# A change to a kernel

A Trainium2 kernel in raw Bass. Each change is traced through the code before it is run; then its result is given, and at the end why.

## The inputs

From the reference program:

~~~python
kernel_name = 'mk_adj_resnorm_d1_adj_r2_607cfe'
_drawn_inputs = setup_inputs
def setup_inputs(seed: int=0):
    np.random.seed(seed)
    _w = jnp.asarray
    def _rec_inputs():
        import jax
        import jax.numpy as jnp
        _gk = jax.random.key(seed)
        x = -0.0002928 + 1 * jax.random.normal(jax.random.fold_in(_gk, 1), (16, 512, 256), jnp.float32)
        _a = jax.random.bernoulli(jax.random.fold_in(_gk, 2), 0.0078125, (16, 512, 512))
        _a = jnp.logical_or(_a, jnp.eye(512, dtype=bool))
        adj = _a.astype(jnp.int32)
        return (x, adj)
    x, adj = _rec_inputs()
    def _L0_gnn_setup():
        import jax, jax.numpy as jnp
        import numpy as np
        B, N, D = (8, 512, 256)
        NH = 8
        DK = D // NH
        key = jax.random.key(seed)
        ks = jax.random.split(key, 6)
        x = jax.random.normal(ks[0], (B, N, D), dtype=jnp.float32)
        adj = jax.random.randint(ks[1], (B, N, N), 0, 2, dtype=jnp.int32)
        adj = jnp.maximum(adj, jnp.eye(N, dtype=jnp.int32)[None])
        s = 1.0 / np.sqrt(D)
        Wq = jax.random.normal(ks[2], (D, D), dtype=jnp.float32) * s
        Wk = jax.random.normal(ks[3], (D, D), dtype=jnp.float32) * s
        Wv = jax.random.normal(ks[4], (D, D), dtype=jnp.float32) * s
        Wo = jax.random.normal(ks[5], (D, D), dtype=jnp.float32) * s
        return {'x': x, 'adj': adj, 'Wq': Wq, 'Wk': Wk, 'Wv': Wv, 'Wo': Wo}
    _L0_gnn_all = _L0_gnn_setup()
    _L0_gnn_in = {k: v for k, v in _L0_gnn_all.items() if k in ('Wq', 'Wk', 'Wv', 'Wo')}
    del _L0_gnn_all
    return {'x': x, 'adj': adj, 'L0_gnn_Wq': _L0_gnn_in['Wq'], 'L0_gnn_Wk': _L0_gnn_in['Wk'], 'L0_gnn_Wv': _L0_gnn_in['Wv'], 'L0_gnn_Wo': _L0_gnn_in['Wo']}
def setup_inputs(seed=0):
    import zlib
    import numpy as np
    out = dict(_drawn_inputs(seed))
    spreads = {}
    factors = {}
    for name, (base, spread) in spreads.items():
        noise = np.random.default_rng([zlib.crc32(name.encode()), seed]).standard_normal(out[name].shape)
        drawn = base * np.exp(spread * noise) if base else spread * noise
        out[name] = jnp.asarray(drawn.astype(out[name].dtype))
    for name, factor in factors.items():
        out[name] = (out[name] * factor).astype(out[name].dtype)
    return out
~~~

## The kernel

This version passes the check below.

~~~python
from contextlib import ExitStack
import concourse.bass as bass
from concourse import mybir
F32 = mybir.dt.float32
F32R = mybir.dt.float32r
BF16 = mybir.dt.bfloat16
I32 = mybir.dt.int32
ALU = mybir.AluOpType
ACT = mybir.ActivationFunctionType
B, N, D, H = 16, 512, 256, 8
DK = D // H
P = 128
NT = N // P
KT = D // P
HG = P // DK
G = H // HG
TILES = H * NT
ROWS = 3 * DK
SCALE = 1.0 / float(DK) ** 0.5
MASKED = -1.0e30
EPS = 1e-5
PACKS = 6 * 16
QUADS = TILES // HG
SLOTS = 4
SEEDED = (0, 1, 2, 3, 4, 5)
AHEAD = 2
ST_BANKS = 3
WARM_UP = 20
FIRST, LAST = -3, B
LEAD = 8
class Batch:
    def __init__(self, off):
        self.off = off
    def plus(self, n):
        return Batch(self.off + n)
    @property
    def parity(self):
        return self.off % 2
    @property
    def exists(self):
        return 0 <= self.off < B
    def count(self, per_batch, k):
        return self.off * per_batch + k
    def count_of_parity(self, per_batch, k):
        return (self.off // 2) * per_batch + k
    @property
    def index(self):
        return self.off
def place(n):
    return n // (NT * HG), n // HG % NT, n % HG
def tile_at(b, n):
    return b.plus(n // TILES), n % TILES
def timed(table, b):
    def held_back(line):
        return table is not EXTRA and line[1] == "qk" and line[2] >= 2 and line[-1] == 2
    if b.off == -2:
        return [line for line in table if not held_back(line)]
    if b.off == -1:
        early = [(-1,) + line[1:] for line in table if (line[1], line[-1]) in EARLY]
        back = [(2 * line[2] - 4,) + line[1:-1] + (1,) for line in table if held_back(line)]
        return sorted(early + back + [line for line in table if (line[1], line[-1]) not in EARLY],
                      key=lambda line: line[0])
    return table
def wait(eng, sem, value):
    if value > 0:
        eng.wait_ge(sem, value)
def wait_apart(eng, sem, value, passed):
    if value > 0:
        eng.wait_ge(sem, value).then_inc(passed, 1)
def run_periods(eng, period):
    for b in range(FIRST, LAST + 1):
        period(Batch(b))
EARLY = (("x_t", 2), ("mask_t", 1), ("v", 1))
SYNC_JOBS = [("x", 1, 2), ("max", 1, 0), ("pack", 1, 1), ("adj", 1, 2), ("max", 0, 1), ("pack", 0, 2), ("x", 0, 3),
             ("store", 0, -1), ("residual", 0, 0), ("adj", 0, 3)]
EXTRA = [(0, "den", 1, 0, -1), (1, "pv", 0, 0, 0), (1, "max_t", 1, 0, 0), (1, "x_t", 0, 0, 2), (2, "pv", 0, 1, 0),
         (3, "mask_t", 0, 0, 1), (4, "out", 0, 0, -1), (7, "out", 0, 1, -1), (8, "out", 1, 0, -1),
         (8, "out", 1, 1, -1), (9, "x_t", 1, 0, 2), (10, "pv", 0, 2, 0), (10, "pv", 0, 3, 0), (11, "qk", 0, 0, 2),
         (12, "qk", 0, 1, 2), (13, "qk", 1, 0, 2), (14, "qk", 1, 1, 2), (15, "mask_t", 1, 0, 1), (16, "pv", 1, 0, 0),
         (17, "den", 0, 0, 0), (17, "max_t", 0, 0, 1), (17, "pv", 1, 1, 0), (19, "v", 0, 0, 1), (20, "v", 0, 1, 1),
         (22, "v", 1, 0, 1), (23, "v", 1, 1, 1), (24, "pv", 1, 2, 0), (24, "pv", 1, 3, 0), (26, "qk", 2, 0, 2),
         (27, "qk", 2, 1, 2), (28, "qk", 3, 0, 2), (30, "qk", 3, 1, 2)]
SHORT = [(job, part, rel) for _, job, part, piece, rel in EXTRA if job != "pv" and piece == 0]
SCALAR_EXTRA = [(1, "max_t", 1, 0), (2, "x_t", 0, 2), (4, "mask_t", 0, 1), (4, "mask_t", 1, 1), (9, "x_t", 1, 2),
                (11, "evac", 0, 0), (12, "qk", 0, 2), (14, "qk", 1, 2), (16, "mask_t", 2, 1), (16, "mask_t", 3, 1),
                (17, "max_t", 0, 1), (19, "rows", 0, -1), (20, "v", 0, 1), (23, "rows", 1, -1), (23, "rows", 2, -1),
                (24, "v", 1, 1), (28, "rows", 3, -1), (28, "qk", 2, 2), (31, "qk", 3, 2), (31, "evac", 1, 0)]
GPSIMD_EXTRA = [(0, "attn", 1, -1), (13, "rstd", 0, -1), (15, "attn", 0, 0)]
VECTOR_EXTRA = [(0, "turn", 1, -1), (1, "invert", 1, -1), (1, "spread", 1, -1), (2, "x_t", 0, 2), (7, "mask", 0, 2),
                (8, "out", 0, -1), (8, "stats", 0, -1), (9, "out", 1, -1), (9, "x_t", 1, 2), (10, "stats", 1, -1),
                (12, "mask", 1, 2), (13, "qk", 0, 2), (14, "mean", 0, -1), (15, "qk", 1, 2), (15, "shift", 0, -1),
                (17, "turn", 0, 0), (17, "invert", 0, 0), (19, "spread", 0, 0), (23, "mask", 2, 2),
                (28, "mask", 3, 2), (30, "qk", 2, 2), (31, "qk", 3, 2)]
def graph_attention(nc, x, adj, wq, wk, wv, wo, out):
    with ExitStack() as ctx:
        def sb(name, shape, dt):
            return ctx.enter_context(nc.sbuf_tensor(name, shape, dt))
        def psum(name):
            return ctx.enter_context(nc.psum_tensor(name, [P, 512], F32))
        def sem(name):
            return ctx.enter_context(nc.semaphore(name))
        w_o = sb("w_o", [P, KT, D], F32)
        w_hi = {n: sb(f"w_hi_{n}", [P, KT, D], F32R) for n in "qkv"}
        w_lo = {n: sb(f"w_lo_{n}", [P, KT, D], F32R) for n in "qkv"}
        ident = sb("ident", [P, P], F32)
        ident_bf = sb("ident_bf", [P, P], BF16)
        ones = sb("ones", [P, DK], F32)
        minus_half = sb("minus_half", [P, NT], F32)
        x_in = sb("x_in", [P, NT // 2, D], F32)
        adj_in = sb("adj_in", [P, NT // 2, N], I32)
        y = sb("y", [P, NT, D], F32)
        mask = [sb(f"mask{p}", [P, NT, N], BF16) for p in range(2)]
        mask_t = [sb(f"mask_t{p}", [P, NT, N], BF16) for p in range(2)]
        x_hi = [sb(f"x_hi{p}", [P, KT, N], F32R) for p in range(2)]
        x_lo = [sb(f"x_lo{p}", [P, KT, N], F32R) for p in range(2)]
        hi = [sb(f"hi_{n}{g}", [P, N], F32R) for g in range(G) for n in "qk"]
        lo = [sb(f"lo_{n}{g}", [P, N], F32R) for g in range(G) for n in "qk"]
        q_pack = [sb(f"q_pack{p}", [P, H, N], F32R) for p in range(2)]
        k_pack = [sb(f"k_pack{p}", [P, H, N], F32R) for p in range(2)]
        v_sb = [sb(f"v_sb{p}", [P, NT, D], F32) for p in range(2)]
        row_max = [sb(f"row_max{p}", [P, NT, H], F32) for p in range(2)]
        probs_t = sb("probs_t", [P, SLOTS, HG, N], F32)
        probs_sum = [sb(f"probs_sum{g}", [P, HG, N], F32) for g in range(G)]
        den_t = sb("den_t", [P, N], F32)
        inv_t = sb("inv_t", [P, N], F32)
        inv_den = sb("inv_den", [P, N // DK], F32)
        attn_t = [sb(f"attn_t{g}", [P, N], F32) for g in range(G)]
        stats = sb("stats", [P, NT, 6], F32)
        mean_var = sb("mean_var", [P, NT, 2], F32)
        var_eps = sb("var_eps", [P, NT], F32)
        rstd = sb("rstd", [P, NT], F32)
        shift = sb("shift", [P, NT], F32)
        ps_s = [psum(f"ps_s{i}") for i in range(2)]
        ps_st = [psum(f"ps_st{i}") for i in range(ST_BANKS)]
        ps_pv = psum("ps_pv")
        ps_short = [psum(f"ps_short{i}") for i in range(2)]
        w_loaded = {n: sem(f"w_{n}_loaded") for n in "qkvo"}
        x_loaded = [sem(f"x_loaded{i}") for i in range(2)]
        adj_loaded = sem("adj_loaded")
        residual_loaded = sem("residual_loaded")
        packs_laid = [[sem(f"packs_laid{p}{g}") for g in range(G)] for p in range(2)]
        max_laid = [[sem(f"max_laid{p}{g}") for g in range(G)] for p in range(2)]
        out_stored = sem("out_stored")
        bits_set = sem("bits_set")
        x_t_ready = sem("x_t_ready")
        qk_ready = sem("qk_ready")
        max_t_ready = sem("max_t_ready")
        mask_t_ready = sem("mask_t_ready")
        v_ready = sem("v_ready")
        out_ready = sem("out_ready")
        scores_ready = sem("scores_ready")
        scores_t_ready = sem("scores_t_ready")
        den_ready = sem("den_ready")
        pv_ready = sem("pv_ready")
        mask_seeded = sem("mask_seeded")
        w_hi_made = sem("w_hi_made")
        x_hi_copied = sem("x_hi_copied")
        hi_copied = sem("hi_copied")
        max_copied = sem("max_copied")
        mask_t_copied = sem("mask_t_copied")
        v_copied = sem("v_copied")
        pv_copied = sem("pv_copied")
        probs_ready = sem("probs_ready")
        consts_made = sem("consts_made")
        mask_made = sem("mask_made")
        w_lo_made = sem("w_lo_made")
        x_lo_copied = sem("x_lo_copied")
        lo_copied = sem("lo_copied")
        max_done = sem("max_done")
        den_turned = sem("den_turned")
        den_inverted = sem("den_inverted")
        inv_den_made = sem("inv_den_made")
        attn_ready = sem("attn_ready")
        residual_added = sem("residual_added")
        stats_made = sem("stats_made")
        mean_var_made = sem("mean_var_made")
        normed = sem("normed")
        dve_passed = sem("dve_passed")
        sp_passed = sem("sp_passed")
        zeroed = sem("zeroed")
        idents_made = sem("idents_made")
        ones_row_made = sem("ones_row_made")
        probs_summed = sem("probs_summed")
        var_eps_made = sem("var_eps_made")
        rstd_made = sem("rstd_made")
        shift_made = sem("shift_made")
        def seeds_before(n):
            return sum(i % (2 * NT) in SEEDED for i in range(n))
        def slot_of(g, t):
            return (g * NT + t) % SLOTS
        def bank_before(n):
            return n - ST_BANKS if n >= ST_BANKS else (TILES - 1 - (TILES - 1 - n) % ST_BANKS) - TILES
        x_v = x.rearrange("b (t p) d -> b p t d", p=P)
        adj_v = adj.rearrange("b (t p) m -> b p t m", p=P)
        out_v = out.rearrange("b (t p) d -> b p t d", p=P)
        SHORT_READ = {"x_t": (x_lo_copied, 2), "qk": (lo_copied, 4), "max_t": (max_copied, 2),
                      "mask_t": (mask_t_copied, 4), "v": (v_copied, 2), "out": (residual_added, 2),
                      "den": (den_turned, 2)}
        def among_first(b):
            return b.off < 2
        def x_in_of(b, half):
            return y[:, 2 - 2 * b.off:4 - 2 * b.off, :] if half == 1 and among_first(b) else x_in[:, :, :]
        def sums_alone(b, g):
            return b.off == B - 1 and g == G - 1
        def bank_number(job, part):
            return [(j, p) for j, p, _ in SHORT].index((job, part)) % 2
        def own_bank(job, b):
            return job == "qk" and b.off == 0
        def bank_of(job, part, b):
            if own_bank(job, b):
                return (ps_s[0], ps_s[1], ps_pv, ps_st[0])[part]
            return ps_short[bank_number(job, part)]
        def wait_short_bank(eng, b, job, part, rel):
            if own_bank(job, b.plus(rel)):
                return
            period, bank = b, bank_number(job, part)
            while period.off > FIRST:
                in_bank = [(j, p, r) for _, j, p, piece, r in timed(EXTRA, period)
                           if (j, p, r) in SHORT and piece == 0 and bank_number(j, p) == bank
                           and period.plus(r).exists and not own_bank(j, period.plus(r))]
                if period is b:
                    in_bank = in_bank[:in_bank.index((job, part, rel))]
                if in_bank:
                    job, part, rel = in_bank[-1]
                    s, per = SHORT_READ[job]
                    wait(eng, s, period.plus(rel).count(per, per // 2 * (part + 1) if job == "mask_t" else part + 1))
                    return
                period = period.plus(-1)
        block = ctx.enter_context(nc.Block())
        @block.sync
        def _(sp):
            def lay_out(b, g):
                wait_apart(sp, scores_t_ready, b.count(TILES, NT * HG * (g + 1) - 2 * TILES), sp_passed)
                for i, (pack, srcs) in enumerate(((q_pack, (hi[2 * g], lo[2 * g], hi[2 * g])),
                                                 (k_pack, (hi[2 * g + 1], hi[2 * g + 1], lo[2 * g + 1])))):
                    wait_apart(sp, lo_copied, b.count(4, 2 * g + i + 1), sp_passed)
                    for c, src in enumerate(srcs):
                        sp.dma_start(pack[b.parity][c:ROWS:3, g * HG:(g + 1) * HG, :].bitcast(F32),
                                     src[:, :].bitcast(F32)).then_inc(packs_laid[b.parity][g], 16)
            def lay_out_max(b, g):
                wait_apart(sp, max_copied, b.count(2, g + 1), sp_passed)
                pack = q_pack[b.parity]
                sp.dma_start(pack[ROWS:ROWS + 1, g * HG + 1:(g + 1) * HG, :].bitcast(F32),
                             pack[ROWS + 1:ROWS + HG, g * HG, :].bitcast(F32)).then_inc(max_laid[b.parity][g], 16)
            def load_x(b, half):
                if half == 0 or not among_first(b):
                    wait_apart(sp, x_t_ready, b.count(2, half), sp_passed)
                sp.dma_start(x_in_of(b, half), x_v[b.index, :, 2 * half:2 * half + 2, :]).then_inc(x_loaded[half], 16)
            def load_adj(b, half):
                wait_apart(sp, mask_made, b.count(NT, 2 * half), sp_passed)
                sp.dma_start(adj_in[:, :, :], adj_v[b.index, :, 2 * half:2 * half + 2, :]).then_inc(adj_loaded, 16)
            def load_residual(b, _):
                wait_apart(sp, out_stored, b.count(16, 0), sp_passed)
                sp.dma_start(y[:, :, :], x_v[b.index]).then_inc(residual_loaded, 16)
            def store(b, _):
                wait_apart(sp, normed, b.count(NT, NT), sp_passed)
                sp.dma_start(out_v[b.index], y[:, :, :]).then_inc(out_stored, 16)
            jobs = {"x": load_x, "adj": load_adj, "pack": lay_out, "max": lay_out_max, "residual": load_residual,
                    "store": store}
            def period(b):
                if b.off == FIRST + 1:
                    load_x(Batch(1), 0)
                    load_x(Batch(1), 1)
                for job, part, rel in SYNC_JOBS:
                    if b.plus(rel).exists and not (job == "x" and among_first(b.plus(rel))):
                        jobs[job](b.plus(rel), part)
            load_x(Batch(0), 0)
            load_x(Batch(0), 1)
            run_periods(sp, period)
            sp.wait_ge(out_stored, 16 * B)
        @block.tensor
        def _(pe):
            pe.wait_ge(idents_made, 2)
            pe.wait_ge(consts_made, 1)
            for bank in ps_st:
                for t in range(NT):
                    mm = pe.matmul(bank[:, t * P:(t + 1) * P], ident_bf[:, :], ident_bf[:, :], start=(t == 0),
                                   stop=(t == NT - 1), skip_group_check=True)
            mm.then_inc(bits_set, 1)
            for _ in range(WARM_UP):
                pe.matmul(ps_pv[:, 0:P], ident_bf[:, :], ident_bf[:, :], start=True, stop=True)
            def scores(b, n):
                g, t, i = place(n)
                if n % (NT * HG) == 0:
                    wait(pe, packs_laid[b.parity][g], b.count_of_parity(PACKS, PACKS))
                wait(pe, max_done, b.count(TILES, n - 1))
                pe.matmul(ps_s[n % 2][:, :], q_pack[b.parity][0:ROWS, g * HG + i, t * P:(t + 1) * P],
                          k_pack[b.parity][0:ROWS, g * HG + i, :], start=True, stop=True).then_inc(scores_ready, 1)
            def scores_transposed(b, n):
                g, t, i = place(n)
                if n % (NT * HG) == 0:
                    wait(pe, max_laid[b.parity][g], b.count_of_parity(16, 16))
                    if b.off < 2:
                        pe.wait_ge(ones_row_made, b.off + 1)
                bank, seeded = ps_st[n % ST_BANKS], seeds_before(n + 1) > seeds_before(n)
                if seeded:
                    pe.wait_ge(mask_seeded, b.count(seeds_before(TILES), seeds_before(n + 1)))
                else:
                    wait(pe, probs_ready, b.count(TILES, bank_before(n) + 1))
                    if n < 2 * HG:
                        pe.wait_ge(mask_t_copied, b.count(NT, NT))
                mm = pe.matmul(bank[:, :], k_pack[b.parity][0:ROWS + 1, g * HG + i, t * P:(t + 1) * P],
                               q_pack[b.parity][0:ROWS + 1, g * HG + i, :], start=not seeded, stop=seeded,
                               skip_group_check=True)
                if not seeded:
                    mm = pe.matmul(bank[:, :], ident_bf[:, :], mask_t[b.parity][:, t, :], start=False, stop=True,
                                   skip_group_check=True)
                mm.then_inc(scores_t_ready, 1)
            def probs_times_v(b, g, t):
                wait(pe, probs_ready, b.count(TILES, HG * (g * NT + t + 1)))
                if t == 0:
                    wait(pe, v_copied, b.count(2, 2))
                    wait(pe, pv_copied, b.count(2, g))
                for i in range(HG):
                    h = g * HG + i
                    mm = pe.matmul(ps_pv[i * DK:(i + 1) * DK, :], v_sb[b.parity][:, t, h * DK:(h + 1) * DK],
                                   probs_t[:, slot_of(g, t), i, :], start=(t == 0), stop=(t == NT - 1))
                mm.then_inc(pv_ready, 1)
            def denominators(b, g, _, bank):
                if sums_alone(b, g):
                    wait(pe, probs_ready, b.count(TILES, NT * HG * (g + 1)))
                    tiles = [[probs_t[:, slot_of(g, t), i, :] for i in range(HG)] for t in range(NT)]
                else:
                    wait(pe, probs_summed, b.count(2 * (NT - 1), (NT - 1) * (g + 1)))
                    tiles = [[probs_sum[g][:, i, :] for i in range(HG)]]
                for t, heads in enumerate(tiles):
                    for i, tile in enumerate(heads):
                        mm = pe.matmul(bank[i * DK:(i + 1) * DK, :], ones[:, :], tile,
                                       start=(t == 0), stop=(t == len(tiles) - 1))
                mm.then_inc(den_ready, 1)
            def x_transposed(b, u, _, bank):
                pe.wait_ge(x_loaded[u], b.count(16, 16))
                for k in range(KT):
                    for i in range(2):
                        at = (2 * k + i) * P
                        mm = pe.transpose(bank[:, at:at + P], x_in_of(b, u)[:, i, k * P:(k + 1) * P], ident[:, :])
                mm.then_inc(x_t_ready, 1)
            def project_qk(b, u, k, bank):
                wait(pe, x_lo_copied, b.count(2, 2))
                if b.off == 0 and u < 2:
                    pe.wait_ge(w_lo_made, u + 1)
                n, cols = "qk"[u % 2], slice(u // 2 * P, (u // 2 + 1) * P)
                for i, (w, xt) in enumerate(((w_hi, x_hi), (w_hi, x_lo), (w_lo, x_hi))):
                    mm = pe.matmul(bank[:, :], w[n][:, k, cols], xt[b.parity][:, k, :],
                                   start=(k == 0 and i == 0), stop=(k == KT - 1 and i == 2))
                if k == KT - 1:
                    mm.then_inc(qk_ready, 1)
            def project_v(b, u, i, bank):
                wait(pe, x_lo_copied, b.count(2, 2))
                if b.off == 0:
                    pe.wait_ge(w_lo_made, 3)
                at = slice((2 * u + i) * P, (2 * u + i + 1) * P)
                for k in range(KT):
                    for p, (xt, w) in enumerate(((x_hi, w_hi), (x_hi, w_lo), (x_lo, w_hi))):
                        mm = pe.matmul(bank[:, i * D:(i + 1) * D], xt[b.parity][:, k, at], w["v"][:, k, :],
                                       start=(k == 0 and p == 0), stop=(k == KT - 1 and p == 2))
                if i == 1:
                    mm.then_inc(v_ready, 1)
            def max_transposed(b, g, _, bank):
                wait(pe, max_done, b.count(TILES, NT * HG * (g + 1)))
                for t in range(NT):
                    mm = pe.transpose(bank[0:HG, t * P:(t + 1) * P], row_max[b.parity][:, t, g * HG:(g + 1) * HG],
                                      ident[:, :])
                mm.then_inc(max_t_ready, 1)
            def mask_transposed(b, u, _, bank):
                wait(pe, mask_made, b.count(NT, NT))
                half = bank[:, :].bitcast(BF16)
                for mt in (2 * u, 2 * u + 1):
                    for t in range(NT):
                        at = (mt % 2) * N + t * P
                        mm = pe.transpose(half[:, at:at + P], mask[b.parity][:, t, mt * P:(mt + 1) * P], ident_bf[:, :])
                mm.then_inc(mask_t_ready, 1)
            def project_out(b, u, i, bank):
                wait(pe, attn_ready, b.count(2, 2))
                if b.off == 0:
                    pe.wait_ge(w_loaded["o"], 16)
                t = 2 * u + i
                for g in range(G):
                    mm = pe.matmul(bank[:, i * D:(i + 1) * D], attn_t[g][:, t * P:(t + 1) * P],
                                   w_o[:, g, :], start=(g == 0), stop=(g == G - 1))
                if i == 1:
                    mm.then_inc(out_ready, 1)
            jobs = {"x_t": x_transposed, "qk": project_qk, "v": project_v, "max_t": max_transposed,
                    "mask_t": mask_transposed, "out": project_out, "den": denominators}
            def period(b):
                for pos in range(-1, TILES):
                    batch, n = tile_at(b, pos + LEAD)
                    if batch.exists and pos >= 0:
                        scores_transposed(batch, n)
                    if b.plus(1).exists and pos >= 0:
                        scores(b.plus(1), pos)
                    for after, job, part, piece, rel in timed(EXTRA, b):
                        batch = b.plus(rel)
                        if after != pos or not batch.exists:
                            continue
                        if job == "pv":
                            probs_times_v(batch, part, piece)
                            continue
                        if piece == 0:
                            wait_short_bank(pe, b, job, part, rel)
                        jobs[job](batch, part, piece, bank_of(job, part, batch))
            run_periods(pe, period)
        @block.scalar
        def _(act):
            for i, (n, w) in enumerate(zip("qkvo", (wq, wk, wv, wo))):
                w_to = probs_t[:, 0, i, :].rearrange("p (k n) -> p k n", k=KT) if n in "qkv" else w_o[:, :, :]
                act.dma_start(w_to, w.rearrange("(k p) n -> p k n", p=P)).then_inc(w_loaded[n], 16)
            def split_weights(i):
                act.wait_ge(w_loaded["qkv"[i]], 16)
                act.copy(w_hi["qkv"[i]][:, :, :], probs_t[:, 0, i, :].rearrange("p (k n) -> p k n", k=KT)
                         ).then_inc(w_hi_made, 1)
            split_weights(0)
            split_weights(1)
            def probs(b, n):
                g, t, i = place(n)
                if i == 0:
                    wait(act, pv_ready, b.count(QUADS, n // HG - SLOTS + 1))
                    wait(act, probs_summed, b.count(2 * (NT - 1), (NT - 1) * (g - 1) + max(1, t)))
                act.wait_ge(scores_t_ready, b.count(TILES, n + 1))
                act.activation(probs_t[:, slot_of(g, t), i, :], ps_st[n % ST_BANKS][:, :], ACT.Exp,
                               scale=SCALE).then_inc(probs_ready, 1)
            def seed(b, n):
                if seeds_before(n + 1) > seeds_before(n):
                    if n == 0:
                        act.wait_ge(bits_set, 1)
                        act.wait_ge(mask_t_copied, b.count(NT, NT))
                    wait(act, probs_ready, b.count(TILES, bank_before(n) + 1))
                    act.copy(ps_st[n % ST_BANKS][:, :], mask_t[b.parity][:, place(n)[1], :]).then_inc(mask_seeded, 1)
            def copy_x_hi(b, u, bank):
                wait(act, qk_ready, b.count(4, -4))
                wait(act, v_ready, b.count(2, -2))
                act.wait_ge(x_t_ready, b.count(2, u + 1))
                act.copy(x_hi[b.parity][:, :, 2 * u * P:2 * (u + 1) * P],
                         bank[:, :].rearrange("p (k n) -> p k n", k=KT)).then_inc(x_hi_copied, 1)
            def copy_hi(b, u, bank):
                if b.plus(-1).exists:
                    act.wait_ge(packs_laid[b.plus(-1).parity][u // 2], b.plus(-1).count_of_parity(PACKS, PACKS))
                act.wait_ge(qk_ready, b.count(4, u + 1))
                act.copy(hi[u][:, :], bank[:, :]).then_inc(hi_copied, 1)
            def copy_v(b, u, bank):
                wait(act, pv_ready, b.count(QUADS, -QUADS))
                act.wait_ge(v_ready, b.count(2, u + 1))
                act.copy(v_sb[b.parity][:, 2 * u:2 * u + 2, :],
                         bank[:, :].rearrange("p (t d) -> p t d", t=2)).then_inc(v_copied, 1)
            def copy_max(b, g, bank):
                act.wait_ge(max_t_ready, b.count(2, g + 1))
                act.mul(q_pack[b.parity][ROWS:ROWS + HG, g * HG, :], bank[0:HG, :], -1.0).then_inc(max_copied, 1)
            def copy_mask_t(b, mt, bank):
                if mt == 0:
                    wait(act, scores_t_ready, b.count(TILES, -TILES))
                act.wait_ge(mask_t_ready, b.count(2, mt // 2 + 1))
                act.copy(mask_t[b.parity][:, mt, :], bank[:, :].bitcast(BF16)[:, mt % 2 * N:(mt % 2 + 1) * N]
                         ).then_inc(mask_t_copied, 1)
            def copy_pv(b, g, _):
                act.wait_ge(pv_ready, b.count(QUADS, NT * (g + 1)))
                wait(act, out_ready, b.count(2, 0))
                act.activation(attn_t[g][:, :], ps_pv[:, :], ACT.Relu).then_inc(pv_copied, 1)
            def normalise_rows(b, t, _):
                if t == 0:
                    act.wait_ge(shift_made, b.count(1, 1))
                act.activation(y[:, t, :], y[:, t, :], ACT.Identity, bias=shift[:, t:t + 1],
                               scale=rstd[:, t:t + 1]).then_inc(normed, 1)
            jobs = {"x_t": copy_x_hi, "qk": copy_hi, "v": copy_v, "max_t": copy_max, "mask_t": copy_mask_t,
                    "evac": copy_pv, "rows": normalise_rows}
            def period(b):
                if b.off == -1:
                    split_weights(2)
                for pos in range(-1, TILES):
                    batch, n = tile_at(b, pos + LEAD)
                    if batch.exists and pos >= 0:
                        probs(batch, n)
                    batch, n = tile_at(b, pos + LEAD + AHEAD)
                    if batch.exists and pos >= 0:
                        seed(batch, n)
                    for after, job, part, rel in timed(SCALAR_EXTRA, b):
                        if after == pos and b.plus(rel).exists:
                            half = part // 2 if job == "mask_t" else part
                            bank = None if job in ("evac", "rows") else bank_of(job, half, b.plus(rel))
                            jobs[job](b.plus(rel), part, bank)
            run_periods(act, period)
        @block.vector
        def _(dve):
            dve.memset(minus_half[:, :], -0.5)
            dve.memset(ones[:, :], 1.0).then_inc(consts_made, 1)
            def split_weights(i):
                dve.wait_ge(w_hi_made, i + 1)
                dve.tensor_tensor(w_lo["qkv"[i]][:, :, :], probs_t[:, 0, i, :].rearrange("p (k n) -> p k n", k=KT),
                                  w_hi["qkv"[i]][:, :, :].bitcast(F32), ALU.subtract).then_inc(w_lo_made, 1)
            split_weights(0)
            split_weights(1)
            def maximum(b, n):
                g, t, i = place(n)
                if n == 0:
                    wait(dve, max_t_ready, b.count(2, -2))
                    dve.wait_ge(mask_made, b.count(NT, NT))
                wait_apart(dve, scores_ready, b.count(TILES, n + 1), dve_passed)
                dve.tensor_tensor_reduce(ps_s[n % 2][:, :], ps_s[n % 2][:, :], mask[b.parity][:, t, :], 1.0, -3.0e38,
                                         ALU.add, ALU.max, row_max[b.parity][:, t, g * HG + i:g * HG + i + 1]
                                         ).then_inc(max_done, 1)
            def copy_x_lo(b, u):
                dve.wait_ge(x_hi_copied, b.count(2, u + 1))
                half = slice(2 * u * P, 2 * (u + 1) * P)
                x_t = bank_of("x_t", u, b)[:, :].rearrange("p (k n) -> p k n", k=KT)
                dve.tensor_tensor(x_lo[b.parity][:, :, half], x_t,
                                  x_hi[b.parity][:, :, half].bitcast(F32), ALU.subtract).then_inc(x_lo_copied, 1)
            def copy_lo(b, u):
                bank = bank_of("qk", u, b)
                dve.wait_ge(hi_copied, b.count(4, u + 1))
                dve.tensor_tensor(lo[u][:, :], bank[:, :], hi[u][:, :].bitcast(F32),
                                  ALU.subtract).then_inc(lo_copied, 1)
            def make_mask(b, t):
                if t == 0:
                    wait(dve, mask_t_ready, b.count(2, -2))
                if t % 2 == 0:
                    dve.wait_ge(adj_loaded, b.count(32, 8 * t + 16))
                dve.tensor_scalar(mask[b.parity][:, t, :], adj_in[:, t % 2, :], 0, MASKED,
                                  ALU.is_equal, ALU.mult).then_inc(mask_made, 1)
            def turn(b, g):
                dve.wait_ge(den_ready, b.count(2, g + 1))
                dve.transpose(den_t[:, :], bank_of("den", g, b)[:, :]).then_inc(den_turned, 1)
            def invert(b, g):
                dve.wait_ge(den_turned, b.count(2, g + 1))
                dve.reciprocal(inv_den[:, :], den_t[:, 0:N:DK]).then_inc(den_inverted, 1)
            def spread(b, g):
                wait(dve, attn_ready, b.count(2, g))
                dve.wait_ge(den_inverted, b.count(2, g + 1))
                each = inv_den[:, :].rearrange("p (c o) -> p c o", o=1).broadcast_to([P, N // DK, DK])
                dve.transpose(inv_t[:, :].rearrange("p (c r) -> p c r", r=DK), each).then_inc(inv_den_made, 1)
            def add_residual(b, u):
                dve.wait_ge(residual_loaded, b.count(16, 16))
                dve.wait_ge(out_ready, b.count(2, u + 1))
                rows = y[:, 2 * u:2 * u + 2, :].rearrange("p t d -> p (t d)")
                dve.tensor_tensor(rows, bank_of("out", u, b)[:, :], rows, ALU.add).then_inc(residual_added, 1)
            def statistics(b, u):
                dve.wait_ge(residual_added, b.count(2, u + 1))
                for t in (2 * u, 2 * u + 1):
                    dve.bn_stats(stats[:, t, :], y[:, t, :]).then_inc(stats_made, 1)
            def mean_and_variance(b, _):
                wait(dve, normed, b.count(NT, 0))
                wait_apart(dve, stats_made, b.count(NT, NT), dve_passed)
                for t in range(NT):
                    ins = dve.bn_aggr(mean_var[:, t, :], stats[:, t, :])
                ins.then_inc(mean_var_made, 1)
                dve.wait_ge(mean_var_made, b.count(1, 1))
                dve.tensor_scalar(var_eps[:, :], mean_var[:, :, 1], EPS, None, ALU.add).then_inc(var_eps_made, 1)
            def make_shift(b, _):
                dve.wait_ge(rstd_made, b.count(1, 1))
                dve.scalar_tensor_tensor(out=shift[:, :], in0=mean_var[:, :, 0], scalar=-1.0, in1=rstd[:, :],
                                         op0=ALU.mult, op1=ALU.mult).then_inc(shift_made, 1)
            jobs = {"mask": make_mask, "turn": turn, "invert": invert, "spread": spread, "x_t": copy_x_lo,
                    "qk": copy_lo, "out": add_residual, "stats": statistics, "mean": mean_and_variance,
                    "shift": make_shift}
            def period(b):
                if b.off == -1:
                    split_weights(2)
                for pos in range(-1, TILES):
                    if b.plus(1).exists and pos >= 0:
                        maximum(b.plus(1), pos)
                    for after, job, part, rel in timed(VECTOR_EXTRA, b):
                        if after == pos and b.plus(rel).exists:
                            jobs[job](b.plus(rel), part)
            run_periods(dve, period)
        @block.gpsimd
        def _(pool):
            for n, idt in enumerate((ident, ident_bf)):
                pool.memset(idt[:, :], 0.0).then_inc(zeroed, 1)
                pool.wait_ge(zeroed, n + 1)
                pool.affine_select(out=idt[:, :], in_=idt[:, :], compare_op=ALU.not_equal, fill=1.0, base=0,
                                   pattern=[[-1, P]], channel_multiplier=1).then_inc(idents_made, 1)
            for p in range(2):
                pool.wait_ge(idents_made if p == 0 else ones_row_made, 2 - p)
                pool.memset(k_pack[p][ROWS:P, :, :].bitcast(F32), 1.0).then_inc(ones_row_made, 1)
            pool.wait_ge(ones_row_made, 2)
            pool.wait_ge(consts_made, 1)
            def sum_probs(b, g, t):
                if t == 1:
                    wait(pool, den_ready, b.count(2, g - 1))
                pool.wait_ge(probs_ready, b.count(TILES, HG * (g * NT + t + 1)))
                if t == 1:
                    so_far = probs_t[:, slot_of(g, 0), :, :]
                else:
                    so_far = probs_sum[g][:, :, :]
                    pool.wait_ge(probs_summed, b.count(2 * (NT - 1), (NT - 1) * g + t - 1))
                for i in range(HG):
                    ins = pool.tensor_tensor(probs_sum[g][:, i, :], so_far[:, i, :], probs_t[:, slot_of(g, t), i, :],
                                             ALU.add)
                ins.then_inc(probs_summed, 1)
            def reciprocal_std(b, _):
                pool.wait_ge(var_eps_made, b.count(1, 1))
                pool.tensor_tensor(rstd[:, :], var_eps[:, :], minus_half[:, :], ALU.pow).then_inc(rstd_made, 1)
            def normalise(b, g):
                pool.wait_ge(pv_copied, b.count(2, g + 1))
                pool.wait_ge(inv_den_made, b.count(2, g + 1))
                pool.tensor_tensor(attn_t[g][:, :], attn_t[g][:, :], inv_t[:, :], ALU.mult).then_inc(attn_ready, 1)
            jobs = {"rstd": reciprocal_std, "attn": normalise}
            def period(b):
                for pos in range(-1, TILES):
                    batch, n = tile_at(b, pos + LEAD)
                    g, t, i = place(n)
                    if batch.exists and i == HG - 1 and t > 0 and pos >= 0 and not sums_alone(batch, g):
                        sum_probs(batch, g, t)
                    for after, job, part, rel in timed(GPSIMD_EXTRA, b):
                        if after == pos and b.plus(rel).exists:
                            jobs[job](b.plus(rel), part)
            run_periods(pool, period)
def kernel(x, adj, L0_gnn_Wq, L0_gnn_Wk, L0_gnn_Wv, L0_gnn_Wo):
    import numpy as np
    import concourse.bacc as bacc
    from concourse.bass_utils import run_bass_kernel_spmd
    nc = bacc.Bacc("TRN2", target_bir_lowering=False, num_devices=1)
    arrays = {"in_x": x, "in_adj": adj, "in_wq": L0_gnn_Wq, "in_wk": L0_gnn_Wk, "in_wv": L0_gnn_Wv, "in_wo": L0_gnn_Wo}
    for name in ("in_wq", "in_wk"):
        arrays[name] = np.asarray(arrays[name]).reshape(D, G, HG, DK).transpose(0, 1, 3, 2).reshape(D, D)
    arrays = {name: np.ascontiguousarray(a) for name, a in arrays.items()}
    ins = [nc.dram_tensor(name, a.shape, mybir.dt.from_np(a.dtype), kind="ExternalInput").ap()
           for name, a in arrays.items()]
    out = nc.dram_tensor("out", (B, N, D), F32, kind="ExternalOutput").ap()
    graph_attention(nc, *ins, out)
    result = run_bass_kernel_spmd(nc, [arrays], core_ids=[0])
    return result.results[0]["out"]
~~~

## The check

Each version is built for the chip and then run in the instruction-level simulator with its race detector on. The run must end, and the outputs must be finite and agree with the reference within bounds. A version can fail by a data race, a semaphore race, a deadlock, NaN or inf, wrong values, a read of memory that it has not written, or a refusal by the build. The simulator fills memory that was never written with NaN and refuses most reads of bytes that still belong to an earlier tile.

## Change 1, to the kernel above

~~~diff
--- before.py
+++ after.py
@@ -70,8 +70,8 @@
 def run_periods(eng, period):
     for b in range(FIRST, LAST + 1):
         period(Batch(b))
-EARLY = (("x_t", 2), ("mask_t", 1), ("v", 1))
-SYNC_JOBS = [("x", 1, 2), ("max", 1, 0), ("pack", 1, 1), ("adj", 1, 2), ("max", 0, 1), ("pack", 0, 2), ("x", 0, 3),
+EARLY = (("x_turn", 2), ("x_t", 2), ("mask_t", 1), ("v", 1))
+SYNC_JOBS = [("x", 0, 3), ("max", 1, 0), ("pack", 1, 1), ("adj", 1, 2), ("max", 0, 1), ("pack", 0, 2), ("x", 1, 3),
              ("store", 0, -1), ("residual", 0, 0), ("adj", 0, 3)]
 EXTRA = [(0, "den", 1, 0, -1), (1, "pv", 0, 0, 0), (1, "max_t", 1, 0, 0), (1, "x_t", 0, 0, 2), (2, "pv", 0, 1, 0),
          (3, "mask_t", 0, 0, 1), (4, "out", 0, 0, -1), (7, "out", 0, 1, -1), (8, "out", 1, 0, -1),
@@ -86,11 +86,12 @@
                 (17, "max_t", 0, 1), (19, "rows", 0, -1), (20, "v", 0, 1), (23, "rows", 1, -1), (23, "rows", 2, -1),
                 (24, "v", 1, 1), (28, "rows", 3, -1), (28, "qk", 2, 2), (31, "qk", 3, 2), (31, "evac", 1, 0)]
 GPSIMD_EXTRA = [(0, "attn", 1, -1), (13, "rstd", 0, -1), (15, "attn", 0, 0)]
-VECTOR_EXTRA = [(0, "turn", 1, -1), (1, "invert", 1, -1), (1, "spread", 1, -1), (2, "x_t", 0, 2), (7, "mask", 0, 2),
-                (8, "out", 0, -1), (8, "stats", 0, -1), (9, "out", 1, -1), (9, "x_t", 1, 2), (10, "stats", 1, -1),
-                (12, "mask", 1, 2), (13, "qk", 0, 2), (14, "mean", 0, -1), (15, "qk", 1, 2), (15, "shift", 0, -1),
-                (17, "turn", 0, 0), (17, "invert", 0, 0), (19, "spread", 0, 0), (23, "mask", 2, 2),
-                (28, "mask", 3, 2), (30, "qk", 2, 2), (31, "qk", 3, 2)]
+VECTOR_EXTRA = [(0, "turn", 1, -1), (1, "invert", 1, -1), (1, "spread", 1, -1), (1, "x_turn", 0, 2),
+                (2, "x_t", 0, 2), (7, "mask", 0, 2), (8, "out", 0, -1), (8, "stats", 0, -1), (8, "x_turn", 1, 2),
+                (9, "out", 1, -1), (9, "x_t", 1, 2), (10, "stats", 1, -1), (12, "mask", 1, 2), (13, "qk", 0, 2),
+                (14, "mean", 0, -1), (15, "qk", 1, 2), (15, "shift", 0, -1), (17, "turn", 0, 0),
+                (17, "invert", 0, 0), (19, "spread", 0, 0), (23, "mask", 2, 2), (28, "mask", 3, 2), (30, "qk", 2, 2),
+                (31, "qk", 3, 2)]
 def graph_attention(nc, x, adj, wq, wk, wv, wo, out):
     with ExitStack() as ctx:
         def sb(name, shape, dt):
@@ -106,7 +107,7 @@
         ident_bf = sb("ident_bf", [P, P], BF16)
         ones = sb("ones", [P, DK], F32)
         minus_half = sb("minus_half", [P, NT], F32)
-        x_in = sb("x_in", [P, NT // 2, D], F32)
+        x_in = sb("x_in", [P, NT, D], F32)
         adj_in = sb("adj_in", [P, NT // 2, N], I32)
         y = sb("y", [P, NT, D], F32)
         mask = [sb(f"mask{p}", [P, NT, N], BF16) for p in range(2)]
@@ -191,6 +192,7 @@
         def bank_before(n):
             return n - ST_BANKS if n >= ST_BANKS else (TILES - 1 - (TILES - 1 - n) % ST_BANKS) - TILES
         x_v = x.rearrange("b (t p) d -> b p t d", p=P)
+        x_blocks = x.rearrange("b (a j) (k c i) -> b k c j a i", j=DK, c=HG, i=DK)
         adj_v = adj.rearrange("b (t p) m -> b p t m", p=P)
         out_v = out.rearrange("b (t p) d -> b p t d", p=P)
         SHORT_READ = {"x_t": (x_lo_copied, 2), "qk": (lo_copied, 4), "max_t": (max_copied, 2),
@@ -198,8 +200,10 @@
                       "den": (den_turned, 2)}
         def among_first(b):
             return b.off < 2
-        def x_in_of(b, half):
-            return y[:, 2 - 2 * b.off:4 - 2 * b.off, :] if half == 1 and among_first(b) else x_in[:, :, :]
+        def x_in_of(b):
+            return y if b.off == 1 else x_in
+        def in_blocks(b):
+            return x_in_of(b)[:, :, :].rearrange("p t d -> p (t d)").rearrange("p (k a i) -> p k a i", k=KT, i=DK)
         def sums_alone(b, g):
             return b.off == B - 1 and g == G - 1
         def bank_number(job, part):
@@ -242,10 +246,15 @@
                 pack = q_pack[b.parity]
                 sp.dma_start(pack[ROWS:ROWS + 1, g * HG + 1:(g + 1) * HG, :].bitcast(F32),
                              pack[ROWS + 1:ROWS + HG, g * HG, :].bitcast(F32)).then_inc(max_laid[b.parity][g], 16)
-            def load_x(b, half):
-                if half == 0 or not among_first(b):
-                    wait_apart(sp, x_t_ready, b.count(2, half), sp_passed)
-                sp.dma_start(x_in_of(b, half), x_v[b.index, :, 2 * half:2 * half + 2, :]).then_inc(x_loaded[half], 16)
+            def load_first_x(half):
+                rows = slice(2 * half, 2 * half + 2)
+                sp.dma_start(x_in[:, rows, :], x_v[0, :, rows, :]).then_inc(x_loaded[0], 16)
+            def load_x(b, k):
+                if not among_first(b):
+                    wait_apart(sp, x_t_ready, b.count(2, 0), sp_passed)
+                for c in range(HG):
+                    sp.dma_start(in_blocks(b)[c * DK:(c + 1) * DK, k, :, :], x_blocks[b.index, k, c]
+                                 ).then_inc(x_loaded[b.parity], 16)
             def load_adj(b, half):
                 wait_apart(sp, mask_made, b.count(NT, 2 * half), sp_passed)
                 sp.dma_start(adj_in[:, :, :], adj_v[b.index, :, 2 * half:2 * half + 2, :]).then_inc(adj_loaded, 16)
@@ -264,8 +273,8 @@
                 for job, part, rel in SYNC_JOBS:
                     if b.plus(rel).exists and not (job == "x" and among_first(b.plus(rel))):
                         jobs[job](b.plus(rel), part)
-            load_x(Batch(0), 0)
-            load_x(Batch(0), 1)
+            load_first_x(0)
+            load_first_x(1)
             run_periods(sp, period)
             sp.wait_ge(out_stored, 16 * B)
         @block.tensor
@@ -329,11 +338,13 @@
                                        start=(t == 0), stop=(t == len(tiles) - 1))
                 mm.then_inc(den_ready, 1)
             def x_transposed(b, u, _, bank):
-                pe.wait_ge(x_loaded[u], b.count(16, 16))
+                if b.off > 0:
+                    return
+                pe.wait_ge(x_loaded[0], 16 * (u + 1))
                 for k in range(KT):
                     for i in range(2):
                         at = (2 * k + i) * P
-                        mm = pe.transpose(bank[:, at:at + P], x_in_of(b, u)[:, i, k * P:(k + 1) * P], ident[:, :])
+                        mm = pe.transpose(bank[:, at:at + P], x_in[:, 2 * u + i, k * P:(k + 1) * P], ident[:, :])
                 mm.then_inc(x_t_ready, 1)
             def project_qk(b, u, k, bank):
                 wait(pe, x_lo_copied, b.count(2, 2))
@@ -396,7 +407,7 @@
                         if job == "pv":
                             probs_times_v(batch, part, piece)
                             continue
-                        if piece == 0:
+                        if piece == 0 and not (job == "x_t" and batch.off > 0):
                             wait_short_bank(pe, b, job, part, rel)
                         jobs[job](batch, part, piece, bank_of(job, part, batch))
             run_periods(pe, period)
@@ -497,6 +508,15 @@
                 dve.tensor_tensor_reduce(ps_s[n % 2][:, :], ps_s[n % 2][:, :], mask[b.parity][:, t, :], 1.0, -3.0e38,
                                          ALU.add, ALU.max, row_max[b.parity][:, t, g * HG + i:g * HG + i + 1]
                                          ).then_inc(max_done, 1)
+            def turn_x(b, u):
+                if b.off == 0:
+                    return
+                wait_short_bank(dve, b.plus(-2), "x_t", u, 2)
+                n = 16 * 2 * HG
+                dve.wait_ge(x_loaded[b.parity], n * (b.off // 2 + b.parity) + 32 * (1 - b.parity))
+                dve.transpose(bank_of("x_t", u, b)[:, :].rearrange("p (k n) -> p k n", k=KT),
+                              in_blocks(b)[:, :, u * 2 * HG:(u + 1) * 2 * HG, :].rearrange("p k a i -> p k (a i)")
+                              ).then_inc(x_t_ready, 1)
             def copy_x_lo(b, u):
                 dve.wait_ge(x_hi_copied, b.count(2, u + 1))
                 half = slice(2 * u * P, 2 * (u + 1) * P)
@@ -547,7 +567,7 @@
                 dve.wait_ge(rstd_made, b.count(1, 1))
                 dve.scalar_tensor_tensor(out=shift[:, :], in0=mean_var[:, :, 0], scalar=-1.0, in1=rstd[:, :],
                                          op0=ALU.mult, op1=ALU.mult).then_inc(shift_made, 1)
-            jobs = {"mask": make_mask, "turn": turn, "invert": invert, "spread": spread, "x_t": copy_x_lo,
+            jobs = {"mask": make_mask, "turn": turn, "invert": invert, "spread": spread, "x_turn": turn_x, "x_t": copy_x_lo,
                     "qk": copy_lo, "out": add_residual, "stats": statistics, "mean": mean_and_variance,
                     "shift": make_shift}
             def period(b):
~~~

### Trace

1. The diff, in order.
 - `EARLY` gains `("x_turn", 2)`.
 - `SYNC_JOBS`: `("x", 0, 3)` moves to the front, and `("x", 1, 2)` becomes `("x", 1, 3)` after `pack`.
 - `VECTOR_EXTRA` gains `x_turn` parts 0 and 1, at positions 1 and 8.
 - `x_in` doubles to `[P, NT, D]`; views `x_blocks` and `in_blocks` are new, and `x_in_of(b)` loses its `half` (batch 1 uses `y`).
 - `load_first_x` puts both halves of batch 0 on `x_loaded[0]`. `load_x(b, k)` issues four DMAs on `x_loaded[b.parity]` and waits `x_t_ready`.
 - `x_transposed` on PE runs for batch 0 only. `turn_x` on DVE writes the short bank and increments `x_t_ready`.

2. Shapes. `x_blocks[b, k, c]` has dims j, a, i = 32, 16, 32. The destination `in_blocks(b)[c*32:(c+1)*32, k, :, :]` is [32, 16, 32]. Partition c*32+j at (k, a, i) holds x[a*32+j, k*128+c*32+i]. After 32×32 block transposes, partition c*32+i at column a*32+j holds that element, which is x transposed. Half u takes a from 8u to 8u+7, so 256 columns for each k and 512 in all: one bank. The source is fp32 SBUF, and DVE may write 4-byte elements to PSUM. The values close.

3. Space. `x_in` grows by 2 × 256 × 4 = 2048 bytes per partition. The growth is small, so no sum is formed.

4. Short banks. Numbering `SHORT` gives den1 0, max_t1 1, x_t0 0, mask_t0 1, out0 0, out1 1, x_t1 0, so both x_t parts use bank 0. Does DVE wait for a read that it has yet to issue? In a steady period, part 0 follows den1, read by `turn` at position 0 before position 1. Part 1 follows out0, read by `add_residual` at position 8, earlier in the table. In period -1 the DVE order is x_turn0, x_t0, x_turn1, x_t1, and part 1 waits `x_lo_copied` for x_t0, already issued. The explicit waits order the bank, and PE's next user still waits `x_lo_copied`. Closed.

5. `x_t_ready` now has two incrementing engines. PE gives 1 and 2. DVE's batch-1 turn waits `x_lo_copied` ≥ 2, which follows `x_hi_copied` and the two PE increments. The increments are ordered.

6. `x_loaded` totals. Batch 1 has 8 DMAs = 128, and the wait is 128·(0+1) = 128. Batch 2 has 32 + 128 = 160, and the wait is 128 + 32 = 160. Batch 3 waits 256. These wait for full totals.
 Batch 0 differs: `load_first_x(0)` and `load_first_x(1)` are issued with nothing between them, both on `x_loaded[0]`, while PE waits `16 * (u + 1)`, so 16 for u = 0. Can the second DMA's partial increments help reach 16? The Trainium skill's page "DMA: Bandwidth & Descriptors" says that each engine posts its own +1, that completion is not FIFO per issuing engine, and that two DMAs in flight on one semaphore can satisfy such a wait early. On the chip this is a real hazard. Whether the simulator's detector treats two DMAs of one queue as unordered is not shown. It is a possible semaphore race.

7. Use of `y`. Batch 1 is loaded into `y` at period -2 and turned at period -1. The batch-0 residual load comes at period 0, after SP's period -1 wait for `x_t_ready` ≥ 4 in `load_x(Batch(2), 0)`. The overwrite is ordered.

8. SP order in period -1. `("x", 0, 3)` is batch 2, waiting `x_t_ready` ≥ 4. DVE makes both batch-1 turns at position -1, before any `maximum` of period -1. Their data was issued in period -2. ACT's first copy needs only count 3; its next mask copies need PE's mask transposes, and those masks were made in period -2. This wait ends.

9. SP order in period 0. The first job is `("x", 0, 3)`, which is `load_x(Batch(3), 0)`, with `wait_apart(sp, x_t_ready, b.count(2, 0), sp_passed)`: value 3·2 + 0 = 6. The contributions are 2 from batch 0, 2 from batch 1 and 2 from batch 2. The sixth is `turn_x(Batch(2), 1)`, placed by `(8, "x_turn", 1, 2)` in DVE's period 0.
 Only after this wait does SP reach `("max", 1, 0)`, which is `lay_out_max(Batch(0), 1)`, the first increment of `max_laid[0][1]`.

10. Does DVE reach position 8's extras without that job? In its loop `maximum(b.plus(1), pos)` precedes the extras. At position 8 it is `maximum(Batch(1), 8)`, waiting `scores_ready` ≥ 32 + 9 = 41. PE produces number 41 with `scores(Batch(1), 8)` at its position 8.
 At that same position PE first runs `scores_transposed` on tile 8 + `LEAD` = 16 of batch 0. `place(16)` gives g = 1, t = 0, i = 0, and 16 % 16 = 0, so it executes `wait(pe, max_laid[b.parity][g], b.count_of_parity(16, 16))`: `max_laid[0][1]` ≥ 16.

11. The cycle:
 - SP waits for `x_t_ready` = 6.
 - The sixth increment follows DVE's `maximum(1, 8)`.
 - That needs PE's `scores(1, 8)`.
 - PE's `scores(1, 8)` is behind `scores_transposed(0, 16)`.
 - That needs `lay_out_max(0, 1)`, behind SP's wait.
 Could another instruction supply either count? For `b.off > 0` PE's `x_transposed` returns with no increment, and `("max", 0, 1)` uses g = 0. Neither does. The old order broke the cycle: its first SP job, `("x", 1, 2)` on batch 2, waited only for 2·2 + 1 = 5, which PE reached at position 1, and the wait for 6 came after `max` 1. The hang is certain under every schedule.

12. Forecast. The cycle at period 0, position 8 is certain. The shared `x_loaded[0]` of step 6 occurs earlier in time and would be named first if the detector treats DMAs of one queue as unordered. The certain fault is ranked first: the version is expected to hang, with a semaphore race as the main alternative.

Verdict before the run: it deadlocks (chance of passing: 3 in 100).

### Result

The version failed with a semaphore race.

~~~text
SemaphoreRace: PE (I-714) waits for semaphore $104 x_loaded0 >= 16, which can be met by SP (I-52) (incremented it to 16) and also by SP (I-53) (incremented it to 32): on hardware the wait may pass after either.
~~~

## Trying a fix

Step 6 found it: SP's I-52 and I-53 are the two `load_first_x` DMAs, and PE's I-714 waits for 16 of `x_loaded0`. PE must wait for all 32. The deadlock of steps 9 to 11 needs `("x", 0, 3)` behind `("max", 1, 0)`.

~~~diff
--- before.py
+++ after.py
@@ -72,5 +72,5 @@
         period(Batch(b))
 EARLY = (("x_turn", 2), ("x_t", 2), ("mask_t", 1), ("v", 1))
-SYNC_JOBS = [("x", 0, 3), ("max", 1, 0), ("pack", 1, 1), ("adj", 1, 2), ("max", 0, 1), ("pack", 0, 2), ("x", 1, 3),
+SYNC_JOBS = [("max", 1, 0), ("pack", 1, 1), ("x", 0, 3), ("adj", 1, 2), ("max", 0, 1), ("pack", 0, 2), ("x", 1, 3),
              ("store", 0, -1), ("residual", 0, 0), ("adj", 0, 3)]
 EXTRA = [(0, "den", 1, 0, -1), (1, "pv", 0, 0, 0), (1, "max_t", 1, 0, 0), (1, "x_t", 0, 0, 2), (2, "pv", 0, 1, 0),
@@ -341,5 +341,5 @@
                 if b.off > 0:
                     return
-                pe.wait_ge(x_loaded[0], 16 * (u + 1))
+                pe.wait_ge(x_loaded[0], 32)
                 for k in range(KT):
                     for i in range(2):
~~~

PE's 32 counts both first DMAs, and batch 2's increments follow `x_t_ready` 4, so they come after that wait. The 128 and 160 stay exact. SP now meets `max` 1 before its wait for 6, so PE's tile 16 and DVE's position 8 can run; `pack` 1 needs only earlier periods' scores and projections, or in period -1 DVE's positions 0 and 2. The remaining risk is an unseen ordering or value fault in `turn_x`. A pass is likely. Chance of passing: 84 in 100.

The patched version passed the check.

The run confirms that both changes together pass; it tested neither alone, and the patched version was not run on a chip. Waiting for 32 cures the race. It gives up an overlap: for u = 0, PE now waits for the second half of batch 0 as well, which it does not read. The new place of `("x", 0, 3)` keeps the turns on DVE and breaks the cycle of steps 9 to 11: the deadlock arises with that job ahead of `("max", 1, 0)`, and it is the cure that needs it behind.

## Why change 1 failed

The deciding rule is in the Trainium skill's page "DMA: Bandwidth & Descriptors": a DMA's 16 increments come from engines that finish independently, so two DMAs in flight on one semaphore can together reach 16 before the first has landed. Before the change each half of batch 0 had its own `x_loaded[half]`, and batch 1's loads came after SP's wait for `x_t_ready` 2.

A chip would be exposed too: by that page PE could transpose rows of `x_in` not yet loaded. The chip case is not run.

The trace in hindsight. Step 12 went wrong in the ranking. It put the hang in period 0 first because it was certain, and left the race conditional on whether the detector "treats DMAs of one queue as unordered". The page cited in step 6 settles the chip's rule, and PE's wait stands in period -2, long before SP's wait for 6.

The cycle of steps 9 to 11 holds on recount, though no run showed it: the check of the failing version stopped earlier. The patched version puts `("x", 0, 3)` after `("max", 1, 0)` and `("pack", 1, 1)`, so SP issues `lay_out_max(Batch(0), 1)` before it waits for 6, and that cycle is gone.

Step 8 says that batch-1 turns come before any `maximum` of period -1. Both `x_turn` lines are indeed moved to position -1 there by `EARLY`, so it stands.

To carry over. When a change puts two DMA loads on one semaphore and a wait asks for the first load's count alone, not for the total, check that the second load's increments are ordered after that wait, or after the first load's own increments; if they are ordered after neither, report that race ahead of any hang in a later period.
